# A change to a kernel

A Trainium2 kernel in Tile. Each change is traced through the code before it is run; then its result is given, and at the end why.

## The reference

~~~python
import numpy as np
import jax
import jax.numpy as jnp
def _softmax(x, axis=-1):
    return jax.nn.softmax(x, axis=axis)
def _gelu(x):
    return jax.nn.gelu(x, approximate=True)
def _silu(x):
    return jax.nn.silu(x)
def _sigmoid(x):
    return jax.nn.sigmoid(x)
def _layernorm(x, axis=-1, eps=1e-5):
    m = jnp.mean(x, axis=axis, keepdims=True)
    v = jnp.var(x, axis=axis, keepdims=True)
    return (x - m) / jnp.sqrt(v + eps)
def _scatter_add(tgt, idx, src, axis=0):
    return tgt.at[idx].add(src)
def _segment_sum(src, seg, n):
    return jax.ops.segment_sum(src, seg, n)
kernel_name = 'mk_adj_seq_d2_adj_512_3ed22e'
def setup_inputs(seed: int = 0):
    np.random.seed(seed)
    _w = jnp.asarray
    def _rec_inputs():
        import jax
        import jax.numpy as jnp
        _gk = jax.random.key(seed)
        x = 7.22e-05 + 1 * jax.random.normal(jax.random.fold_in(_gk, 1), (64, 256, 512), jnp.float32)
        _a = jax.random.bernoulli(jax.random.fold_in(_gk, 2), 0.03125, (64, 256, 256))
        _a = jnp.logical_or(_a, jnp.swapaxes(_a, -1, -2))
        _a = jnp.logical_or(_a, jnp.eye(256, dtype=bool))
        _af = _a.astype(jnp.float32)
        adj = _af
        return x, adj
    x, adj = _rec_inputs()
    def _L0_gnn_setup():
        import jax, jax.numpy as jnp
        import numpy as np
        BS, N, H = (8, 2048, 512)
        NEG_INF = -1000000000.0
        LEAKY_SLOPE = 0.01
        key = jax.random.key(seed)
        ks = jax.random.split(key, 8)
        feats = jax.random.normal(ks[0], (BS, N, H), dtype=jnp.float32)
        adj = jax.random.randint(ks[1], (BS, N, N), 0, 2).astype(jnp.float32)
        adj = jnp.maximum(adj, jnp.eye(N, dtype=jnp.float32)[None])
        s = 1.0 / np.sqrt(H)
        return {'feats': feats, 'adj_mat': adj, 'fc_w': jax.random.normal(ks[2], (H, H), dtype=jnp.float32) * s, 'fc_b': jax.random.normal(ks[3], (H,), dtype=jnp.float32) * s, 'q_w': jax.random.normal(ks[4], (1, H), dtype=jnp.float32) * s, 'q_b': jax.random.normal(ks[5], (1,), dtype=jnp.float32) * s, 'k_w': jax.random.normal(ks[6], (1, H), dtype=jnp.float32) * s, 'k_b': jax.random.normal(ks[7], (1,), dtype=jnp.float32) * s}
    _L0_gnn_all = _L0_gnn_setup()
    _L0_gnn_in = {k: v for k, v in _L0_gnn_all.items() if k in ('fc_w', 'fc_b', 'q_w', 'q_b', 'k_w', 'k_b', )}
    del _L0_gnn_all
    def _L1_gnn_setup():
        import jax, jax.numpy as jnp
        import numpy as np
        NUM_HEADS = 8
        EPS = 1e-09
        key = jax.random.key(seed)
        ks = jax.random.split(key, 8)
        B, N, D = (2, 2048, 512)
        s = 1.0 / np.sqrt(D)
        x = jax.random.normal(ks[0], (B, N, D), dtype=jnp.float32)
        adjacency = jax.random.uniform(ks[1], (B, N, N), dtype=jnp.float32)
        W_q = jax.random.normal(ks[2], (D, D), dtype=jnp.float32) * s
        W_k = jax.random.normal(ks[3], (D, D), dtype=jnp.float32) * s
        W_v = jax.random.normal(ks[4], (D, D), dtype=jnp.float32) * s
        b_q = jnp.zeros((D,), jnp.float32)
        b_k = jnp.zeros((D,), jnp.float32)
        b_v = jnp.zeros((D,), jnp.float32)
        w_g = jax.random.normal(ks[5], (2 * D,), dtype=jnp.float32) * (1.0 / np.sqrt(2 * D))
        b_g = jnp.zeros((), jnp.float32)
        return {'x': x, 'adjacency': adjacency, 'W_q': W_q, 'b_q': b_q, 'W_k': W_k, 'b_k': b_k, 'W_v': W_v, 'b_v': b_v, 'w_g': w_g, 'b_g': b_g}
    _L1_gnn_all = _L1_gnn_setup()
    _L1_gnn_in = {k: v for k, v in _L1_gnn_all.items() if k in ('W_q', 'b_q', 'W_k', 'b_k', 'W_v', 'b_v', 'w_g', 'b_g', )}
    del _L1_gnn_all
    return {
        "x": x,
        "adj": adj,
        "L0_gnn_fc_w": _L0_gnn_in["fc_w"],
        "L0_gnn_fc_b": _L0_gnn_in["fc_b"],
        "L0_gnn_q_w": _L0_gnn_in["q_w"],
        "L0_gnn_q_b": _L0_gnn_in["q_b"],
        "L0_gnn_k_w": _L0_gnn_in["k_w"],
        "L0_gnn_k_b": _L0_gnn_in["k_b"],
        "L1_gnn_W_q": _L1_gnn_in["W_q"],
        "L1_gnn_b_q": _L1_gnn_in["b_q"],
        "L1_gnn_W_k": _L1_gnn_in["W_k"],
        "L1_gnn_b_k": _L1_gnn_in["b_k"],
        "L1_gnn_W_v": _L1_gnn_in["W_v"],
        "L1_gnn_b_v": _L1_gnn_in["b_v"],
        "L1_gnn_w_g": _L1_gnn_in["w_g"],
        "L1_gnn_b_g": _L1_gnn_in["b_g"],
    }
def reference(x, adj, L0_gnn_fc_w, L0_gnn_fc_b, L0_gnn_q_w, L0_gnn_q_b, L0_gnn_k_w, L0_gnn_k_b, L1_gnn_W_q, L1_gnn_b_q, L1_gnn_W_k, L1_gnn_b_k, L1_gnn_W_v, L1_gnn_b_v, L1_gnn_w_g, L1_gnn_b_g):
    import jax
    import jax.numpy as jnp
    def _L0_gnn_ref(feats, adj_mat, fc_w, fc_b, q_w, q_b, k_w, k_b):
        import jax, jax.numpy as jnp
        import numpy as np
        BS, N, H = (8, 2048, 512)
        NEG_INF = -1000000000.0
        LEAKY_SLOPE = 0.01
        feat_proj = jnp.einsum('bnh,oh->bno', feats, fc_w) + fc_b
        q = jnp.einsum('bnh,oh->bno', feat_proj, q_w) + q_b
        k = jnp.einsum('bnh,oh->bno', feat_proj, k_w) + k_b
        logits = q + jnp.swapaxes(k, 2, 1)
        masked = logits + (1.0 - adj_mat) * NEG_INF
        masked = jnp.where(masked >= 0, masked, LEAKY_SLOPE * masked)
        atten = jax.nn.softmax(masked, axis=-1)
        out = jnp.einsum('bnm,bmh->bnh', atten, feat_proj)
        return out + feats
    def _L1_gnn_ref(x, adjacency, W_q, b_q, W_k, b_k, W_v, b_v, w_g, b_g):
        import jax, jax.numpy as jnp
        import numpy as np
        NUM_HEADS = 8
        EPS = 1e-09
        B, N, D = x.shape
        H = NUM_HEADS
        hd = D // H
        Q = (x @ W_q + b_q).reshape(B, N, H, hd)
        K = (x @ W_k + b_k).reshape(B, N, H, hd)
        V = (x @ W_v + b_v).reshape(B, N, H, hd)
        scores = jnp.einsum('bihd,bjhd->bhij', Q, K) / jnp.sqrt(jnp.float32(hd))
        a = x @ w_g[:D]
        c = x @ w_g[D:]
        soul_bias = a[:, :, None] + c[:, None, :] + b_g
        scores = scores + (soul_bias + jnp.log(adjacency + EPS))[:, None, :, :]
        attn = jax.nn.softmax(scores, axis=-1)
        out = jnp.einsum('bhij,bjhd->bihd', attn, V).reshape(B, N, D)
        return out + x
    x = _L0_gnn_ref(x, adj, L0_gnn_fc_w, L0_gnn_fc_b, L0_gnn_q_w, L0_gnn_q_b, L0_gnn_k_w, L0_gnn_k_b)
    x = _L1_gnn_ref(x, adj, L1_gnn_W_q, L1_gnn_b_q, L1_gnn_W_k, L1_gnn_b_k, L1_gnn_W_v, L1_gnn_b_v, L1_gnn_w_g, L1_gnn_b_g)
    return x
~~~

## The kernel

This version passes the check below. Parts that the changes do not touch are left out, as marked.

~~~python
from contextlib import ExitStack
import concourse.bass as bass
import concourse.tile as tile
from concourse import act_sets
from concourse import mybir
from concourse.bass import ts
from concourse.masks import make_identity
from concourse._compat import with_exitstack
F32 = mybir.dt.float32
I32 = mybir.dt.int32
AF = mybir.ActivationFunctionType
ALU = mybir.AluOpType
AX = mybir.AxisListType
ENGINES = {getattr(mybir.EngineType, e) for e in ("PE", "DVE", "Activation", "Pool", "SP")}
P = 128
# ... lines 16 to 38 left out
):
    nc = tc.nc
    NB, N, D = x.shape
    NH = 8
    HD = D // NH
    B = 32
    RS = P // 4
    NC = D // P
    TPG = N // P
    GP = 2
    T = GP * TPG
    TOK = GP * N
    NG = NB // GP
    SCALE = 1.0 / HD**0.5
    HALF = D // 2
# ... lines 54 to 67 left out
    def column(src, tag, pool=const, q=nc.sync):
        t = pool.tile([P, NC], F32, tag=tag, name=tag)
        q.dma_start(t, src.rearrange("(c p) -> p c", p=P))
        return t
    def row(src, tag, pool=const):
        n = src.shape[0]
        t = pool.tile([P, n], F32, tag=tag, name=tag)
        nc.sync.dma_start(t, src.unsqueeze(0).to_broadcast([P, n]))
        return t
    def weights(src, tag, pool):
        t = pool.tile([P, NC, D], F32, tag=tag, name=tag)
        nc.sync.dma_start(t, src.rearrange("(c p) d -> p c d", p=P))
        return t
    def transposed_weights(w, pool, psum, copy):
        t = pool.tile([P, NC, D], F32, tag="fcT", name="fcT")
        for hc in range(NC):
            pt = psum.tile([P, 512], F32, tag="bank", name=f"pfc_{hc}")
            for oc in range(NC):
                nc.tensor.transpose(pt[:, ts(oc, P)], w[:, oc, ts(hc, P)], ident)
            copy(t[:, hc, :], pt)
        return t
    wk_row = const.tile([P, D], F32, tag="wk_row", name="wk_row")
    wq_row = const.tile([P, D], F32, tag="wq_row", name="wq_row")
# ... lines 91 to 94 left out
    def fast():
        main = ExitStack()
        with main:
            one = main.enter_context(tc.tile_pool(name="one", bufs=1))
            wts = main.enter_context(tc.tile_pool(name="wts", bufs=1))
            two = main.enter_context(tc.tile_pool(name="two", bufs=2))
            four = main.enter_context(tc.tile_pool(name="four", bufs=4))
            six = main.enter_context(tc.tile_pool(name="six", bufs=6))
            ps = main.enter_context(
                tc.tile_pool(name="ps", bufs=4, space=bass.MemoryType.PSUM)
            )
            psc = main.enter_context(
                tc.tile_pool(name="psc", bufs=2, space=bass.MemoryType.PSUM)
            )
            def bank(name):
                return ps.tile([P, 512], F32, tag="bank", name=name)
            def pair(name):
                return psc.tile([P, 2, 512], F32, tag="pair", name=name)
            dram = main.enter_context(
                tc.tile_pool(name="dram", bufs=2, space=bass.MemoryType.DRAM)
            )
            drams = main.enter_context(
                tc.tile_pool(name="drams", bufs=4, space=bass.MemoryType.DRAM)
            )
            def load_adj(g):
                a_sb = one.tile([P, TPG, GP * N // B, B], F32, tag="adj", name=f"adj_{g}")
                src = af[ts(g, TOK), :].rearrange(
                    "(b r) (j q c) -> q r j b c", r=B, q=P // B, c=B
                )
                for q in range(P // B):
                    nc.sync.dma_start(a_sb[q * B : (q + 1) * B], src[q])
                return a_sb
            def load_x(g):
                x_sb = one.tile([P, T, D], F32, tag="x", name=f"x_{g}")
                nc.sync.dma_start(x_sb, xf[ts(g, TOK), :].rearrange("(t p) d -> p t d", p=P))
                return x_sb
            ones = const.tile([P, 2, RS], F32, tag="ones", name="ones")
# ... lines 132 to 139 left out
            fc_nat = one.tile([P, T, D], F32, tag="xT", name="fc_nat")
# ... lines 141 to 149 left out
            rows_1 = rows_of_chunks([b_q, b_v], "rows_1", "sms1")
# ... lines 151 to 157 left out
            def columns(rows, cols, name):
                n = rows.shape[0]
                pt = bank(name)
# ... lines 161 to 165 left out
            wgc_row = row(w_g[D : 2 * D], "wgc_row")
            def rows_of_x():
                pr = bank("rows_qk")[0:2, :]
# ... lines 169 to 173 left out
                rows = one.tile([2, D], F32, tag="junk", name="rows_qk_sb")
                nc.scalar.copy(rows, pr)
                return rows
            def spread_rows(rows):
                for n, dst in enumerate((wq_row, wk_row)):
                    pt = bank(f"row_{n}")
# ... lines 180 to 183 left out
                    nc.scalar.copy(dst, pt)
            def constant():
                both = two.tile([P, NC], F32, tag="c", name="qk_col")
                part = two.tile([P, 2, T], F32, tag="kq", name="qk_fcb")
                nc.vector.tensor_tensor(both, qw_col, kw_col, ALU.add)
                nc.vector.tensor_tensor(both, both, fcb_col, ALU.mult)
                nc.vector.tensor_reduce(part[:, 0, 0:1], both, AX.X, ALU.add)
                pk = bank("pk")
                nc.tensor.matmul(
                    pk[:, 0:1], lhsT=part[:, 0, 0:1].to_broadcast([P, P]), rhs=ones[:, 0, 0:1],
                    start=True, stop=True,
                )
                return lambda: nc.vector.scalar_tensor_tensor(
                    kqc, pk[:, 0:1], qb, kb, ALU.add, ALU.add
                )
            def constants_of_projections():
                pc = bank("pc")[:, 0:HALF]
                for c in range(NC):
                    for n, (w, o) in enumerate(((wq_sb, 0), (wq_sb, 1), (wv_sb, 0), (wv_sb, 1))):
                        nc.tensor.matmul(
                            pc[ts(n, RS), :], lhsT=fcb_col[:, c : c + 1].to_broadcast([P, RS]),
                            rhs=w[:, c, o * HALF : (o + 1) * HALF],
                            start=(c == 0), stop=(c == NC - 1), tile_position=(0, n * RS),
                            skip_group_check=True,
                        )
                rows = two.tile([P, HALF], F32, tag="xt", name="pc_rows")
                nc.scalar.copy(rows, pc)
                def add():
                    pt = bank("pct")
                    for m in range(2):
                        nc.tensor.transpose(pt[:, ts(m, P)], rows[:, ts(m, P)], ident)
                    cols = pt[:, 0 : 2 * P].rearrange("p (m n r) -> p n m r", m=2, r=RS)
                    for n, col in enumerate((bq_col, bq_col, bv_col, bv_col)):
                        half = col[:, ts(n % 2, 2)]
                        nc.vector.tensor_tensor(half, half, cols[:, n, :, 0], ALU.add)
                    nc.vector.tensor_tensor(bv_col, bv_col, fcb_col, ALU.add)
                return add
            def block(w, r, c):
                return w[:, 2 * r : 2 * r + 2, c * HALF : (c + 1) * HALF]
            def blocks_of_weights(w, name):
# ... lines 224 to 226 left out
                return [
                    lambda: nc.vector.tensor_tensor(s[:, 1], a11, a21, ALU.subtract),
                    lambda: nc.vector.tensor_tensor(a21, a21, a22, ALU.add),
# ... lines 230 to 239 left out
            def blocks_of_x1(xp, name):
# ... lines 241 to 254 left out
                def copy(n):
                    nc.scalar.copy(place(xc[:, n]), (given[0], given[2], given[3])[n])
                def moving(b):
                    return b.rearrange("p (a t c m) -> p c t a m", a=P // B, t=TPG, m=B)
                blocks = {n: by_chunks(s[:, m]) for n, m in ((5, 0), (6, 1), (7, 2), (4, 3))}
                for n, b in ((1, b11), (2, b21), (3, b22)):
                    blocks[n] = moving(b)
                copies = blocks | {n + 1: by_chunks(xc[:, n]) for n in range(3)}
                return blocks, copies, issue, copy
            class Product:
# ... lines 265 to 267 left out
                def add(self, n, dst, start):
                    a, b = a_w[self.a][n], self.b[n]
                    l, r = (b, a) if self.rows else (a, b)
                    for m in range(2):
                        for k in range(2):
                            o, lk, rk = dst[:, m], l[:, k], r[:, k]
# ... lines 274 to 277 left out
                            nc.tensor.matmul(
                                o, lhsT=lk[:, ts(m, P)] if len(lk.shape) == 2 else lk[:, m], rhs=rk,
                                start=(start and m == 0 and k == 0), stop=(m == 1 and k == 1),
                                skip_group_check=True,
                            )
                def fresh(self, n):
                    dst = bank(f"{self.name}_{n}").rearrange("p (m k) -> p m k", m=2)
                    self.add(n, dst, True)
                    return dst
                def read(self, dst, src, o):
                    if self.bias is None:
                        nc.scalar.copy(dst, src)
                        return
                    for m in range(2):
                        nc.scalar.activation(
                            dst[:, m], src[:, m], AF.Identity,
                            bias=self.bias[:, 2 * o + m : 2 * o + m + 1],
                        )
                def keep(self, src, o, n):
                    s = four.tile([P, 2, HALF], F32, tag="s", name=f"{self.name}_s{n}")
                    self.read(s, src, o)
                    return s
                def sum(self, o, k, src, s):
                    nc.vector.tensor_tensor(self.out(o, k), src, s, ALU.add)
                def p1(self):
                    self.r = self.fresh(1)
                def keep_1(self):
                    self.s1 = self.keep(self.r, 0, 1)
                def p2(self):
                    self.r1 = self.fresh(2)
                def sum_00(self):
                    self.sum(0, 0, self.r1, self.s1)
                def p6(self):
                    self.add(6, self.r, False)
                    self.s2 = self.keep(self.r, 1, 2)
                def p7(self):
                    self.r2 = self.fresh(7)
                def p5(self):
                    self.add(5, self.r, False)
                    self.s4 = self.keep(self.r, 1, 4)
                def sum_11(self):
                    self.sum(1, 1, self.r2, self.s4)
                def p3(self):
                    self.add(3, self.r, False)
                    self.read(self.out(0, 1), self.r, 0)
                def p4(self):
                    self.add(4, self.r2, False)
                def sum_10(self):
                    self.sum(1, 0, self.r2, self.s2)
            class Mixed(Product):
# ... lines 328 to 330 left out
                def keep(self, src, o, n):
                    k = n // 4
                    s = four.tile([P, 2, HALF], F32, tag="s", name=f"{self.name}_s{n}")
                    for m in range(2):
                        nc.scalar.mul(s[:, m], src[:, m], self.recip[:, TPG * k + m : TPG * k + m + 1])
                    nc.gpsimd.tensor_tensor(s, s, self.out(o, k), ALU.add)
                    return s
                def sum(self, o, k, src, s):
                    dst = self.out(o, k)
                    for m in range(2):
                        nc.vector.scalar_tensor_tensor(
                            dst[:, m], src[:, m], self.recip[:, TPG * k + m : TPG * k + m + 1],
                            s[:, m], ALU.mult, ALU.add,
                        )
                def p3(self):
                    self.add(3, self.r, False)
                def sum_01(self):
                    self.sum(0, 1, self.r, self.out(0, 1))
            def dot_rows(src, w_row, init, dst, name):
                junk = one.tile([P, D], F32, tag="junk", name=name)
                nc.vector.tensor_tensor_reduce(
                    out=junk, in0=src, in1=w_row, scale=1.0, scalar=init,
                    op0=ALU.mult, op1=ALU.add, accum_out=dst,
                )
            class Group:
                def __init__(self, g):
                    self.g = g
                    self.kq = two.tile([P, 2, T], F32, tag="kq", name=f"kq_{g}")
# ... lines 359 to 362 left out
                def dot_k(self, t):
                    dot_rows(
                        self.x[:, t, :], wk_row, kqc, self.kq[:, 0, t : t + 1], f"jk_{self.g}_{t}"
                    )
                def dot_q(self, t):
                    dot_rows(
                        self.x[:, t, :], wq_row, 0.0, self.kq[:, 1, t : t + 1], f"jq_{self.g}_{t}"
                    )
                def adjt(self):
                    g = self.g
                    self.am = two.tile([P, TPG, GP, N], F32, tag="am", name=f"am_{g}")
# ... lines 374 to 381 left out
                def queries(self):
                    pt = bank(f"qrow_{self.g}")
# ... lines 384 to 389 left out
                    nc.scalar.copy(self.qrow.rearrange("p n t -> p t n"), pt.rearrange("p (t n) -> p t n", t=T))
# ... lines 391 to 398 left out
                def weights(self, jc):
                    e = self.e0[:, jc].rearrange("p g i -> p (g i)")
                    for gr in range(GP):
                        t = gr * TPG + jc
                        eg = self.e0[:, jc, gr].rearrange("p (t n) -> p t n", t=TPG)
                        nc.vector.scalar_tensor_tensor(
                            eg, self.qrow[:, :, ts(gr, TPG)].rearrange("p n t -> p t n"),
                            self.kq[:, 0, t : t + 1], eg, ALU.add, ALU.add,
                        )
# ... lines 408 to 421 stand in the diff
                def recip(self):
                    pt = bank(f"rc_{self.g}")[:, 0:P]
                    nc.tensor.transpose(pt, self.sms, ident)
                    nc.vector.reciprocal(
                        recip0[:, self.g, :], pt.rearrange("p (t r) -> p t r", t=T)[:, :, 0]
                    )
                def mix(self, c):
                    g = self.g
                    if c == 0:
                        def of_tokens(src):
                            return lambda o, k: src[
# ... lines 433 to 436 left out
                        self.pf = Mixed(
                            f"pf_{g}", "fc", b, of_tokens(self.x), recip0[:, g, :]
                        )
                    y = bank(f"y_{g}_{c}")
                    for gr in range(GP):
                        for j in range(TPG):
                            nc.tensor.matmul(
# ... lines 444 to 446 left out
                                skip_group_check=True,
                            )
                    nc.scalar.copy(self.yT[:, c, :], y)
                def features_first(self):
                    g = self.g
                    xT = one.tile([P, NC, TOK], F32, tag="qT", name=f"xT_{g}")
                    fp = one.tile([P, T, D], F32, tag="v", name=f"fp_{g}")
                    for t in range(T):
                        pt = bank(f"xTp_{g}_{t}")
# ... lines 456 to 462 left out
                    fcT = transposed_weights(fc_nat, wts, ps, nc.scalar.copy)
                    for t in range(T):
                        self.dot_q(t)
                    def product(t):
                        pp = bank(f"fp_{g}_{t}")
# ... lines 468 to 472 left out
                        nc.scalar.copy(fp[:, t, :], pp)
# ... lines 474 to 495 left out
                    for t in range(T):
                        gr, ic = divmod(t, TPG)
                        po = bank(f"x1p_{g}_{t}")
# ... lines 499 to 505 left out
                        nc.vector.scalar_tensor_tensor(
                            self.x[:, t, :], po, recip0[:, g, t : t + 1], self.x[:, t, :],
                            ALU.mult, ALU.add,
# ... lines 509 to 512 left out
                def begin(self):
                    g = self.g
                    def to(dst):
                        return lambda o, k: block(dst, o, k)
# ... lines 517 to 520 left out
                    self.c = two.tile([P, T], F32, tag="c", name=f"c_{g}")
                    self.qT = one.tile([P, NC, TOK], F32, tag="qT", name=f"qT_{g}")
                    self.kT = one.tile([P, NC, TOK], F32, tag="kT", name=f"kT_{g}")
                    self.v = one.tile([P, T, D], F32, tag="v", name=f"v_{g}")
                    b, c, self.xsum, self.copy = blocks_of_x1(self.x1T, f"t1b_{g}")
                    self.pv = Product(f"pv_{g}", "v", c, to_v, True)
                    self.pq = Product(f"pq_{g}", "q", b, to(self.qT), False, bq_col)
                    self.pk = Product(f"pk_{g}", "k", b, to(self.kT), False)
                def send(self, o, k):
                    x1 = self.x[:, TPG * k : TPG * (k + 1), o * HALF : (o + 1) * HALF]
                    xt = two.tile([P, TPG * HALF], F32, tag="xt", name=f"xt_{self.g}_{o}{k}")
                    nc.vector.transpose(
                        xt.rearrange("p (q n m) -> p n q m", q=P // B, m=B), x1
                    )
                    d = drams.tile([P, TPG * HALF], F32, tag="x1", name=f"xd_{self.g}_{o}{k}")
                    nc.sync.dma_start(d, xt)
# ... lines 537 to 547 stand in the diff
                        nc.tensor.transpose(pt[:, ts(c, P)], self.x[:, t, ts(c, P)], ident)
                    for f in range(2):
                        x1T = self.x1T[:, f, t // TPG].rearrange(
                            "p (a t c m) -> p t c a m", a=P // B, t=TPG, m=B
                        )
                        nc.scalar.copy(
                            x1T[:, t % TPG],
                            pt[:, ts(f, HALF)].rearrange("p (c a m) -> p c a m", c=2, m=B),
                        )
                def keys(self, t):
                    dot_rows(
                        self.x[:, t, :], wgc_row, 0.0, self.c[:, t : t + 1], f"jc_{self.g}_{t}"
                    )
                def residual(self, gr):
                    self.xv = one.tile([P, NC, N], F32, tag="oTs", name=f"xv_{self.g}_{gr}")
# ... lines 563 to 567 left out
                            )[:, c % 2],
                            AF.Identity,
                            bias=bv_col[:, c : c + 1],
                        )
                def turn_residual(self, gr):
                    if gr == 0:
                        self.xb = {}
                    self.xb[gr] = two.tile([P, NC * N], F32, tag="xb", name=f"xb_{self.g}_{gr}")
                    nc.vector.transpose(self.xb[gr], self.xv.rearrange("p c i -> p (c i)"))
# ... lines 577 to 583 stand in the diff
                        for pr in range(2):
                            for par in range(2):
                                rows = slice(par * HD, (par + 1) * HD)
                                nc.tensor.matmul(
                                    sc[:, par, pr, :],
                                    lhsT=self.kT[rows, 2 * hg + pr, ts(t, P)],
                                    rhs=self.qT[rows, 2 * hg + pr, ts(gr, N)],
                                    start=True,
                                    stop=True,
                                )
                        if g == NG - 1 and u == 3:
                            if jc == 0:
                                last = one.tile([P, 2, 2, 2, N], F32, tag="x", name="e_last")
                            e = last[:, jc]
                        else:
                            e = six.tile([P, 2, 2, N], F32, tag="e", name=f"e_{g}_{u}_{jc}")
                        nc.scalar.activation(e, sc, AF.Exp, bias=self.c[:, t : t + 1], scale=SCALE)
                        self.e[u, jc] = e
                def factor(self, u, jc):
                    ef = self.e[u, jc].rearrange("p a b i -> p (a b) i")
                    nc.vector.tensor_tensor(
                        ef, ef,
                        self.am[:, jc, u // 2, :].unsqueeze(1).to_broadcast([P, 4, N]), ALU.mult,
                    )
                def both(self, u):
                    self.esum[u] = two.tile([P, 2, 2, N], F32, tag="es", name=f"es_{self.g}_{u}")
                    nc.vector.tensor_tensor(self.esum[u], self.e[u, 0], self.e[u, 1], ALU.add)
                def attend(self, gr):
                    g = self.g
                    self.oTs[gr] = one.tile([P, 2, 512], F32, tag="oTs", name=f"oTs_{g}_{gr}")
                    for hg in range(2):
                        po = bank(f"oT_{g}_{gr}_{hg}")
                        oT = po.rearrange("p (r i) -> p r i", r=2)
                        for pr in range(2):
                            for jc in range(TPG):
                                for par in range(2):
                                    h = 4 * hg + 2 * pr + par
                                    nc.tensor.matmul(
                                        oT[par * HD : (par + 1) * HD, pr, :],
                                        lhsT=self.v[:, gr * TPG + jc, ts(h, HD)],
                                        rhs=self.e[2 * gr + hg, jc][:, par, pr, :],
                                        start=(jc == 0),
                                        stop=(jc == TPG - 1),
                                    )
                        nc.scalar.copy(self.oTs[gr][:, hg, :], po)
                def parts(self, u):
                    g, (gr, hg), nb = self.g, divmod(u, 2), NC * N // B
                    if hg == 0:
                        self.part = two.tile([P, 2, nb], F32, tag="part", name=f"part_{g}_{gr}")
                    pool, tag = ((two, "osb"), (one, "e0"), (one, "e0"), (one, "adj"))[u]
                    turned = pool.tile([P, NC * N], F32, tag=tag, name=f"est_{g}_{u}")
                    nc.vector.transpose(turned, self.esum[u].rearrange("p a b i -> p (a b i)"))
                    nc.vector.tensor_reduce(
                        self.part[:, hg, :], turned.rearrange("p (m c) -> p m c", c=B),
                        AX.X, ALU.add,
                    )
                def totals(self, gr, dst):
                    half = NC * N // B // 2
                    for par in range(2):
                        nc.tensor.matmul(
                            dst[par * HD : (par + 1) * HD, :].rearrange("p (a m) -> p a m", a=2),
                            lhsT=every, rhs=self.part[:, :, par * half : (par + 1) * half],
                            start=True, stop=True, skip_group_check=True,
# ... lines 647 to 652 stand in the diff
                def ratios(self, gr):
                    self.rs = recip1[:, self.g % NR, gr]
                    nc.vector.reciprocal(self.rs.rearrange("p m b -> p (m b)"), self.tot)
                def sums_1(self, gr):
                    g = self.g
                    sm = bank(f"sm_{g}_{gr}")[:, 0:N]
                    for hg in range(2):
                        for n in range(4):
                            nc.tensor.matmul(
                                sm[ts(n, RS), :], lhsT=ones[:, hg, :],
                                rhs=self.esum[2 * gr + hg][:, n // 2, n % 2, :],
                                start=(hg == 0), stop=(hg == 1), tile_position=(0, n * RS),
                                skip_group_check=True,
                            )
                    self.sms1[gr] = two.tile([P, N], F32, tag="xt", name=f"sms1_{g}_{gr}")
                    nc.scalar.copy(self.sms1[gr], sm)
                def sums_of_e(self, gr):
                    g = self.g
                    sm = bank(f"sm_{g}_{gr}")[:, 0:N]
                    for hg in range(2):
                        for jc in range(TPG):
                            for n in range(4):
                                nc.tensor.matmul(
                                    sm[ts(n, RS), :], lhsT=ones[:, hg, :],
                                    rhs=self.e[2 * gr + hg, jc][:, n // 2, n % 2, :],
                                    start=(hg == 0 and jc == 0), stop=(hg == 1 and jc == TPG - 1),
                                    tile_position=(0, n * RS), skip_group_check=True,
                                )
                    self.sms1[gr] = two.tile([P, N], F32, tag="xt", name=f"sms1_{g}_{gr}")
# ... lines 682 to 689 stand in the diff
                    nc.vector.reciprocal(rc, self.st.rearrange("p (b c) -> p c b", c=B)[:, 0:2, :])
                    rs = recip1[:, g % NR, gr].rearrange("p (h n) b -> p h n b", h=2)
                    nc.vector.tensor_copy(rs, rc.unsqueeze(2).to_broadcast([P, 2, 2, nb]))
                    for q in range(4):
                        m = q ^ 1
                        nc.vector.tensor_copy(
                            rs[q * B : (q + 1) * B, :, m % 2, :], rc[m * B : (m + 1) * B]
                        )
# ... lines 698 to 704 stand in the diff
                            [P, NC * nb, B]
# ... lines 706 to 720 stand in the diff
                            blocks, blocks,
                            self.rs[:, ts(hg, 2)].rearrange("p n b -> p (n b)").unsqueeze(2).to_broadcast(
                                [P, 2 * nb, B]
                            ), ALU.mult,
                        )
                        nc.vector.tensor_tensor(o, o, self.xb[gr][:, ts(hg, 512)], ALU.add)
                    self.store(gr, 2 * (nc.sync, nc.scalar) if gr else 4 * (nc.sync,))
                def store(self, gr, queues=4 * (nc.sync,)):
# ... lines 729 to 735 stand in the diff
                n0, n1 = (hi - lo) * T, (hi - lo) * GP * NC * N // B
                ok = one.tile([P, n0 + n1], F32, tag="junk", name=f"ok_{name}")
                for src, a, b in ((recip0[:, lo:hi].rearrange("p g t -> p (g t)"), 0, n0),
                                  (recip1[:, lo % NR : lo % NR + hi - lo].rearrange(
                                      "p g a h b -> p (g a h b)"), n0, n0 + n1)):
                    nc.vector.tensor_scalar(ok[:, a:b], src, R_LOW, None, ALU.is_ge)
                    nc.vector.scalar_tensor_tensor(
                        ok[:, a:b], src, R_HIGH, ok[:, a:b], ALU.is_le, ALU.mult
                    )
                okp = const.tile([P, 1], F32, tag=f"okp_{name}", name=f"okp_{name}")
                nc.vector.tensor_reduce(okp, ok, AX.X, ALU.min)
                if "all" in checked:
                    nc.vector.tensor_tensor(okp, okp, checked["all"], ALU.min)
# ... lines 749 to 756 stand in the diff
                check()
                F("mix:0 mix:1 ysum:0 recip")
                D("divide:1")
                A("parts:0 residual:1")
                F("mix:2 mix:3 ysum:1 ysum:2 ysum:3")
                D("complete:1 store:1")
                F("pf.p1 pf.keep_1 pf.p2 pf.p6 pf.sum_00 begin send:0:0 fetch:0:0")
                A("turn_residual:1 parts:1")
                F("pf.p7 pf.p5")
# ... lines 766 to 774 stand in the diff
                in_range(NG - NR // 2, NG, "last")
                pk = bank("pok")
                nc.tensor.transpose(pk[0:1, 0:P], checked["all"], ident)
                def flag_ready():
                    oks = one.tile([1, 2], F32, tag="oks", name="oks")
                    nc.vector.tensor_reduce(oks[:, 0:1], pk[0:1, 0:P], AX.X, ALU.min)
                    nc.vector.tensor_copy(flag, oks[:, 0:1])
                return flag_ready
            checked, sm0 = {}, {}
            def step(d, a, f, n, check):
                def of(group):
                    def issue(pieces):
                        for piece in pieces.split():
                            name, *args = piece.split(":")
                            if group is None:
# ... lines 790 to 793 left out
                                target = getattr(group, part)
                            getattr(target, name)(*map(int, args))
                    return issue
                D, A, F, X = of(d), of(a), of(f), of(n)
                X("load_adj")
                if a is not None:
                    attention_and_layer_0(D, A, F, X, check)
                else:
                    f.features_first()
# ... lines 803 to 814 stand in the diff
                X("dot_k:0 dot_k:1")
                F("pk.sum_11")
# ... lines 817 to 823 stand in the diff
                    F("residual:1 turn_residual:1")
                    F("pv.p2 scores:0 pv.p6 pv.sum_00 factor:0:0 factor:0:1 scores:1 both:0 pv.p7")
                    F("factor:1:0 factor:1:1 both:1 scores:2 pv.p5 sums_1:0 scores:3 pv.sum_11")
                    F("ratios_t:0 ratios_r:0 factor:2:0 factor:2:1 pv.p3 pv.p4 factor:3:0 pv.sum_10")
                    F("factor:3:1 attend:0 finish:0 sums_of_e:1 attend:1")
                    F("ratios_t:1 ratios_r:1 finish:1")
                    check_ranges()()
                    return
                X("add_eps")
                F("pv.p2 pv.p6")
                X("weights:0")
                F("pv.sum_00 pv.p7 pv.p5")
                X("weights:1")
                A("parts:3")
            with tc.manual_schedule(engines=ENGINES):
                f = Group(0)
                f.x, f.a = x_0, adj_0
                warm = bank("warm")
# ... lines 842 to 847 left out
                for g in range(NG):
                    n = Group(g + 1) if g + 1 < NG else None
                    def check():
                        if d is not None and (d.g % NR == NR - 1 or d.g == NG - NR // 2 - 1):
# ... lines 852 to 854 left out
    def general(pool):
        w = dict(
            fcb_row=row(fc_b, "fcb_row", pool), bv_row=row(b_v, "bv_row", pool),
            wga_row=row(w_g[0:D], "wga_row", pool), wgc_row=row(w_g[D : 2 * D], "gwgc_row", pool),
# ... lines 859 to 865 left out
        with tc.tile_pool(name="gwps", bufs=2, space=bass.MemoryType.PSUM) as wps:
            fcT = transposed_weights(fc_nat, pool, wps, nc.vector.tensor_copy)
        with tc.For_i(0, NG, 1) as g, ExitStack() as stack:
            one = stack.enter_context(tc.tile_pool(name="gone", bufs=1))
            ps = stack.enter_context(
                tc.tile_pool(name="gps", bufs=4, space=bass.MemoryType.PSUM)
            )
            def bank(name):
                return ps.tile([P, 512], F32, tag="gbank", name=name)
# ... lines 875 to 877 left out
            x_sb = tile_of([T, D], "gx")
# ... lines 879 to 881 left out
            def transposed(src, name):
                dst = tile_of([NC, TOK], name)
                for c in range(NC):
                    pt = bank(f"{name}p{c}")
                    for t in range(T):
                        nc.tensor.transpose(pt[:, ts(t, P)], src[:, t, ts(c, P)], ident)
                    nc.vector.tensor_copy(dst[:, c, :], pt)
                return dst
            def product(dst, lhsT, rhs):
                for c in range(NC):
                    nc.tensor.matmul(
                        dst, lhsT=lhsT(c), rhs=rhs(c), start=(c == 0), stop=(c == NC - 1)
                    )
            def dots(src, w_row, init, name):
                dst = tile_of([T], name)
                for t in range(T):
                    junk = tile_of([D], "gjunk")
                    nc.vector.tensor_tensor_reduce(
                        out=junk, in0=src[:, t, :], in1=w_row, scale=1.0, scalar=init,
                        op0=ALU.mult, op1=ALU.add, accum_out=dst[:, t : t + 1],
                    )
                return dst
            def as_row(col, name):
                pt = bank(f"{name}p")
# ... lines 906 to 909 left out
                dst = tile_of([TOK], name)
                nc.vector.tensor_copy(dst, pt)
                return dst
# ... lines 913 to 920 left out
            fpg = tile_of([T, D], "gfp")
            e0 = tile_of([T, N], "ge0")
            sm = tile_of([T], "gsm")
            neg = tile_of([T, N], "gneg")
            nc.vector.tensor_scalar(neg, a_sb, 1.0, 1e9, ALU.subtract, ALU.mult)
            for t in range(T):
                pf = bank(f"gpf{t}")
                product(pf, lambda c: xT[:, c, ts(t, P)], lambda c: fcT[:, c, :])
                nc.vector.tensor_tensor(fpg[:, t, :], pf, w["fcb_row"], ALU.add)
                e = e0[:, t, :]
                nc.vector.scalar_tensor_tensor(
                    e, krow[:, ts(t // TPG, N)], qcol[:, t : t + 1], neg[:, t, :],
                    ALU.add, ALU.add,
                )
                nc.vector.scalar_tensor_tensor(e, e, 0.01, e, ALU.mult, ALU.max)
                softmax(e, sm[:, t : t + 1])
            nc.vector.reciprocal(sm, sm)
            e0T = tile_of([TPG, TOK], "ge0T")
            for j in range(TPG):
                pt = bank(f"gpe{j}")
# ... lines 941 to 943 left out
            x1 = tile_of([T, D], "gx1")
            for t in range(T):
                po = bank(f"gpo{t}")
# ... lines 947 to 951 left out
                nc.vector.scalar_tensor_tensor(
                    x1[:, t, :], po, sm[:, t : t + 1], x_sb[:, t, :], ALU.mult, ALU.add
# ... lines 954 to 960 left out
            for t in range(T):
                nc.vector.scalar_tensor_tensor(
                    bm[:, t, :], crow[:, ts(t // TPG, N)], acol[:, t : t + 1], bm[:, t, :],
                    ALU.add, ALU.add,
# ... lines 965 to 967 left out
            for dst, wt, b, s in (
                (qT, w["wq_sb"], w["bq_col"], SCALE), (kT, w["wk_sb"], w["bk_col"], 1.0)
            ):
                for dc in range(NC):
                    pp = bank(f"gpp{dc}")
                    product(pp, lambda c: wt[:, c, ts(dc, P)], lambda c: x1T[:, c, :])
                    nc.vector.tensor_scalar(
                        dst[:, dc, :], pp, b[:, dc : dc + 1], s, ALU.add, ALU.mult
                    )
            v = tile_of([T, D], "gv")
            for t in range(T):
                pp = bank(f"gpv{t}")
                product(pp, lambda c: x1T[:, c, ts(t, P)], lambda c: w["wv_sb"][:, c, :])
                nc.vector.tensor_tensor(v[:, t, :], pp, w["bv_row"], ALU.add)
            og = tile_of([T, D], "gog")
            for t in range(T):
                j0 = (t // TPG) * TPG
                for h in range(NH):
                    rows = slice((h % 2) * HD, (h % 2 + 1) * HD)
                    sc = bank(f"gsc{t}_{h}")
# ... lines 988 to 992 left out
                    nc.vector.tensor_tensor(e, sc[:, 0:N], bm[:, t, :], ALU.add)
# ... lines 994 to 996 left out
                    pt = bank(f"get{t}_{h}")
# ... lines 998 to 1001 left out
                    o = bank(f"go{t}_{h}")
# ... lines 1003 to 1007 left out
                    nc.vector.scalar_tensor_tensor(
                        og[:, t, ts(h, HD)], o[:, 0:HD], s1, x1[:, t, ts(h, HD)],
                        ALU.mult, ALU.add,
# ... lines 1011 to 1014 left out
    fine = nc.values_load(flag[0:1, 0:1], min_val=0, max_val=1,
                          skip_runtime_bounds_check_because="it is a product of comparisons")
    with tc.If(fine == 0):
        with tc.tile_pool(name="gw", bufs=1) as pool:
# ... lines 1019 to 1048 left out
~~~

## The check

Each version is built for the chip and then run in the instruction-level simulator with its race detector on. The run must end, and the outputs must be finite and agree with the reference within bounds. A version can fail by a data race, a semaphore race, a deadlock, NaN or inf, wrong values, a read of memory that it has not written, or a refusal by the build. The simulator fills memory that was never written with NaN and refuses most reads of bytes that still belong to an earlier tile. Tile gives a tile its slot at its first write; tiles of one tag take their slots in the order in which the code first writes them, while other ready work may be reordered; a deadlock over slots is found when the kernel is built.

## Change 1, to the kernel above

~~~diff
--- before.py
+++ after.py
@@ -408,14 +408,16 @@
                     nc.vector.scalar_tensor_tensor(e, e, 0.01, e, ALU.mult, ALU.max)
                     nc.scalar.activation(e, e, AF.Exp)
                 def sums(self):
-                    sm0["bank"] = bank(f"sm0_{self.g}")
-                    sm = sm0["bank"][:, 0:P]
+                    sm = sm0.pop("bank", None)
+                    begun = sm is not None
+                    sm = (sm if begun else bank(f"sm0_{self.g}"))[:, 0:P]
                     for jc in range(TPG):
                         for t in range(T):
                             gr, ic = divmod(t, TPG)
                             nc.tensor.matmul(
                                 sm[ts(t, RS), :], lhsT=ones[:, 0, :], rhs=self.e0[:, jc, gr, ts(ic, P)],
-                                start=(jc == 0), stop=(jc == TPG - 1), tile_position=(0, t * RS),
+                                start=(jc == 0 and not begun), stop=(jc == TPG - 1),
+                                tile_position=(0, t * RS), skip_group_check=True,
                             )
                     self.sms = one.tile([P, P], F32, tag="sms", name=f"sms_{self.g}")
                     nc.scalar.copy(self.sms, sm)
@@ -537,11 +539,13 @@
                     self.d[o, k] = d
                 def fetch_by_act(self, o, k):
                     self.fetch(o, k, nc.scalar)
-                def fetch(self, o, k, queue=nc.sync):
+                def fetch_by_both(self, o, k):
+                    self.fetch(o, k, two_queues=True)
+                def fetch(self, o, k, queue=nc.sync, two_queues=False):
                     src = self.d[o, k].rearrange("(a r) (q n) -> q r a n", r=B, q=P // B)
                     dst = self.x1T[:, o, k].rearrange("(q r) (a n) -> q r a n", r=B, a=P // B)
                     for q in range(P // B):
-                        queue.dma_start(dst[q], src[q])
+                        (nc.scalar if two_queues and q % 2 else queue).dma_start(dst[q], src[q])
                 def x1t(self, t):
                     pt = bank(f"x1Tp_{self.g}_{t}")
                     for c in range(NC):
@@ -577,7 +581,7 @@
                 def scores(self, u):
                     g, (gr, hg) = self.g, divmod(u, 2)
                     if u == 0:
-                        self.e, self.esum, self.oTs, self.sms1 = {}, {}, {}, {}
+                        self.e, self.esum, self.oTs, self.sms1, self.osb = {}, {}, {}, {}, {}
                     for jc in range(TPG):
                         t = gr * TPG + jc
                         sc = pair(f"sc_{g}_{u}_{jc}").rearrange("p a (b i) -> p a b i", b=2)
@@ -647,6 +651,7 @@
                         )
                     self.tot = dst
                 def totals_1(self):
+                    sm0["bank"] = bank(f"tot_{self.g}_1")
                     self.totals(1, sm0["bank"][:, P : P + NC * N // B])
                 def totals_0(self):
                     self.totals(0, bank(f"tot_{self.g}_0")[:, 0 : NC * N // B])
@@ -682,8 +687,8 @@
                     nc.scalar.copy(self.sms1[gr], sm)
                 def turn(self, gr):
                     g = self.g
-                    self.osb = two.tile([P, NC * N], F32, tag="osb", name=f"osb_{g}_{gr}")
-                    nc.vector.transpose(self.osb, self.oTs[gr].rearrange("p a i -> p (a i)"))
+                    self.osb[gr] = two.tile([P, NC * N], F32, tag="osb", name=f"osb_{g}_{gr}")
+                    nc.vector.transpose(self.osb[gr], self.oTs[gr].rearrange("p a i -> p (a i)"))
                 def ratios_r(self, gr):
                     g, nb = self.g, N // B
                     rc = two.tile([P, 2, nb], F32, tag="rc", name=f"rc_{g}_{gr}")
@@ -698,7 +703,7 @@
                     self.rs = recip1[:, g % NR, gr]
                 def divide(self, gr):
                     nb, rs = N // B, self.rs
-                    blocks = self.osb.rearrange("p (m c) -> p m c", c=B)
+                    blocks = self.osb[gr].rearrange("p (m c) -> p m c", c=B)
                     nc.vector.tensor_tensor(
                         blocks, blocks,
                         rs.rearrange("p m b -> p (m b)").unsqueeze(2).to_broadcast(
@@ -706,15 +711,15 @@
                         ), ALU.mult,
                     )
                 def complete(self, gr):
-                    nc.vector.tensor_tensor(self.osb, self.osb, self.xb[gr], ALU.add)
+                    nc.vector.tensor_tensor(self.osb[gr], self.osb[gr], self.xb[gr], ALU.add)
                 def ratios_t(self, gr):
                     self.st = one.tile([P, N], F32, tag="sms1", name=f"st_{self.g}_{gr}")
                     nc.vector.transpose(self.st, self.sms1[gr])
                 def finish(self, gr):
                     g, nb = self.g, N // B
-                    self.osb = two.tile([P, NC * N], F32, tag="osb", name=f"osb_{g}_{gr}")
+                    self.osb[gr] = two.tile([P, NC * N], F32, tag="osb", name=f"osb_{g}_{gr}")
                     for hg in range(2):
-                        o = self.osb[:, ts(hg, 512)]
+                        o = self.osb[gr][:, ts(hg, 512)]
                         blocks = o.rearrange("p (m c) -> p m c", c=B)
                         nc.vector.transpose(o, self.oTs[gr][:, hg, :])
                         nc.vector.tensor_tensor(
@@ -729,7 +734,7 @@
                     dst = of[ts(self.g * GP + gr, N), :].rearrange(
                         "(b r) (n q c) -> q r n b c", r=B, q=P // B, c=B
                     )
-                    src = self.osb.rearrange("p (n b c) -> p n b c", n=NC, c=B)
+                    src = self.osb[gr].rearrange("p (n b c) -> p n b c", n=NC, c=B)
                     for q in range(P // B):
                         queues[q].dma_start(dst[q], src[q * B : (q + 1) * B])
             def in_range(lo, hi, name):
@@ -749,8 +754,8 @@
                 checked["all"] = okp
             def attention_and_layer_0(D, A, F, X, check):
                 A("pv.sum_11 scores:0")
+                D("totals_1")
                 F("sums")
-                D("totals_1")
                 A("scores:1 pv.p3 pv.p4 factor:0:0 factor:0:1")
                 D("ratios:1")
                 A("both:0 factor:1:0 pv.sum_10 factor:1:1 both:1")
@@ -766,9 +771,9 @@
                 A("scores:2 attend:0 totals_0 scores:3 factor:2:0 factor:2:1")
                 F("pf.sum_11 send:1:1 fetch:1:1")
                 A("ratios:0 turn:0 factor:3:0")
-                F("pf.p3 pf.sum_01 send:0:1 fetch:0:1")
+                F("pf.p3 pf.sum_01 send:0:1")
                 A("factor:3:1")
-                F("pq.p1 pq.keep_1 pf.p4 pf.sum_10 send:1:0 fetch:1:0")
+                F("pq.p1 pq.keep_1 fetch_by_both:0:1 pf.p4 pf.sum_10 send:1:0 fetch:1:0")
                 A("attend:1 both:2 both:3")
                 F("pk.p1 pk.keep_1")
             def check_ranges():
@@ -803,12 +808,16 @@
                     F("pq.p1 pq.keep_1 pk.p1 pk.keep_1")
                 F("xsum:0 xsum:1 xsum:2 pq.p6 keys:2 keys:3 keys:0 keys:1")
                 X("load_x")
-                A("divide:0 complete:0 store:0")
-                F("pq.p7 xsum:3")
+                A("divide:0")
+                F("pq.p7 xsum:3 pq.p2 pq.sum_00")
                 A("turn:1")
-                F("pq.p2 pq.sum_00 pq.p5 pk.p2 pq.sum_11 copy:0 pq.p3 copy:1 copy:2 pk.sum_00 pq.p4")
+                F("pq.p5 pk.p2 pq.sum_11 copy:0 pq.p3 copy:1 copy:2 pk.sum_00")
+                A("complete:0 store:0")
+                F("pq.p4")
                 X("dot_q:0")
                 A("parts:2")
+                if n is None:
+                    A("parts:3")
                 F("pq.sum_10")
                 X("dot_q:1 dot_q:2 dot_q:3 spread adjt")
                 F("pk.p6 pk.p7 pk.p5 residual:0")
@@ -817,7 +826,6 @@
                 X("dot_k:2 dot_k:3")
                 F("turn_residual:0 pv.p1 pv.keep_1 pk.p3 pk.p4 pk.sum_10")
                 if n is None:
-                    A("parts:3")
                     if a is not None:
                         a.totals(1, bank("tot_last")[:, 0 : NC * N // B])
                     A("ratios:1 divide:1 complete:1 store:1")
~~~

### Trace

1. The hunks in order.
- `sums`: takes `sm0.pop("bank", None)` if present, and then drops `start` (`start=(jc == 0 and not begun)`); adds `skip_group_check=True`. Touches PSUM tag "bank", columns 0:128.
- `fetch_by_both` and `fetch`: q = 1, 3 can be issued from `nc.scalar`. Touches DRAM tag "x1" and `x1T`.
- `scores`: `self.osb` becomes a dict at u == 0.
- `totals_1`: allocates the bank `tot_{g}_1` itself and writes columns 128:160 (`NC * N // B` = 4·256/32 = 32).
- `turn`, `divide`, `complete`, `finish`, `store`: index `self.osb[gr]`, tag "osb" in `two`.
- `totals_1` moves ahead of `sums`.
- `fetch:0:1` moves behind `pq.keep_1` as `fetch_by_both:0:1`.
- In `step`: `pq.p2 pq.sum_00` move ahead of `turn:1`; `complete:0 store:0` move behind `turn:1` and `pk.sum_00`.
- `parts:3` of the last step moves up, directly behind `parts:2`.

2. Does `sums` without `start` add onto stale PSUM? `totals` issues two matmuls, par = 0 on partitions 0:64 and par = 1 on 64:128, each `start=True`. The Trainium skill, PSUM — Partial Sum Buffer, states that a first matmul clears the written-bits of the whole 2 KiB bank on the quadrants it writes, and that a later matmul without the flag overwrites where the bit is clear. Both halves together clear all four quadrants and set bits on columns 128:160 only. `sums` then runs jc = 0, t = 0..3 on quadrant t, columns 0:128: bits clear, so it overwrites. jc = 1 finds them set and adds. Columns 128:160 are untouched, so `ratios:1` reads intact totals. The same page states that matmuls start and complete in program order, and `totals` is the tile's first writer under `manual_schedule`. The sum is right.

3. When is `begun` false? With d = None, `D("totals_1")` does nothing and `pop` returns None, so a fresh bank gets `start` at jc = 0. A leftover entry cannot arise in the printed lines: each `totals_1` is followed at once by the `pop`. `features_first` is partly left out; if it calls `sums`, the dict is empty there. `tot_last` uses `a.totals` directly, without `sm0`.

4. Bank slots (bufs = 4). One bank is still taken at this point of the sequence, between `scores:0` and `pv.p3`; only its first writer differs. Its readers remain the ScalarE copy and `ratios:1`, two engines on one bank of one tile, as Tile serializes. `totals_1` reads `self.part`, written by `parts:3` at the end of the earlier step.

5. `pq.p2` ahead of `pq.p5`? Product 2 reads block b21 of `x1T`, product 1 is already kept in `s1`. `sum_00` reads `r1` and `s1`, both made by then, and writes `qT` block (0, 0). Banks held: `pq.r`, `pk.r`, `pq.r2`, and `pq.r1` until `sum_00`. `pk.p2` takes the fourth slot after `sum_00` released it; `pq.sum_00` was also ahead of `pk.p2` before. The relative order among F pieces `p7 xsum:3 p2 sum_00 p5 pk.p2 ...` is identical to the old one, so tag "s" (bufs = 4) sees the same sequence. Only A pieces slid between them.

6. Tag "osb", two slots, middle trip. Writes in code order: `est_{g}_0` (`parts:0`), `osb_{g}_0` (`turn:0`), `osb_{g}_1` (`turn:1`), then `est_{g+1}_0`.
- `est_g_0` is read by its reduce at once and released.
- `turn:0` needs a slot: `osb_{g-1}_1` was stored at `D("complete:1 store:1")`, earlier.
- `turn:1`: `osb_g_0` is now still live, `est_g_0` is released, so the second slot is free.
- `est_{g+1}_0` in the next step: `osb_g_1` is live until `complete:1 store:1`, which comes after `parts:0`; `osb_g_0` was stored at `complete:0 store:0` in the step before, so a slot frees without a later VectorE instruction.
At most two are live, and no cycle forms.

7. The dict. `scores:0` of group a runs at the head of `attention_and_layer_0`, before `turn:0`. In the last step `F("... scores:0 ...")` precedes `finish:0`. `divide:1` of d reads `d.osb[1]`, set at `turn:1`. If left-out lines 359 to 362 set `osb`, `scores` replaces it anyway. `divide:0` uses `self.rs` from `ratios:0`, unmoved.

8. Delayed `complete:0` and tag "xb" (`two`). `xb_a_0` and `xb_a_1` are live. The next allocation is `F("turn_residual:0 ...")`, which stands after `complete:0` in both versions. `residual:0` takes tag "oTs", released by `turn:1` earlier. Nothing between the old and new place writes `xb[0]` or `osb[0]`.

9. Delayed `fetch:0:1`: does `pq.p1` read `x1T[:, 0, 1]`? In the passing order `pq.p1 pq.keep_1` precede `fetch:1:0`, so product 1 needs neither a sum over all blocks nor block (1, 0). The printed map gives `(1, b11), (2, b21), (3, b22)`, with sums only for 4 to 7. The lines that bind b11 are left out. The index o is the feature half, the contraction side, and k the token half. `Product` forms C00 from products 1 and 2, and shares product 1 through 6, 5 and 3 into `out(0, 1)`, which is the Winograd form with product 1 = A11·B11 and product 2 = A12·B21. B21 is then (o = 1, k = 0), B22 (1, 1), and B11 (0, 0), fetched at `fetch:0:0`. Block (0, 1) enters through `xsum`, issued after the fetch. `pk.p1` follows it as well.

10. Legality of the new queue. `fetch_by_act` already passes `nc.scalar`, and the Trainium skill, DMA: Bandwidth & Descriptors, names ACT as a queue for plain copies. The four `dst[q]` are disjoint 32-partition ranges. The reads depend on the `d` tile written by `send:0:1`, a pool tile whose semaphores Tile generates. On ScalarE the DMA issue waits for `send:0:1`, which is earlier in every queue. `d[0, 1]` is read before the next group's sends. The parser calls `fetch_by_both(0, 1)`, matching its signature.

11. Earlier `parts:3` in the last step. It reads `esum[3]` from `both:3`, already issued, writes `part[:, 1]` of the tile made by `parts:2` just before, and allocates tag "adj" in `one`. The prior "adj" tile belongs to group f, since `X("load_adj")` is void with n = None. In an ordinary step `load_adj` takes that slot at the step's head, so the readers of f's tile (`adjt` and its neighbours) were issued in the previous step. The following X pieces are void. The move also frees tag "es" earlier than `both:0` needs it, which removes pressure.

12. Weighing. No fault was found in the printed lines. The riskiest new access is the accumulation in `sums` without `start`, closed by `start=True` on both halves in `totals` with disjoint columns 0:128 and 128:160. Second is the delayed fetch, closed by product 1 using b11. What remains is a check on groups or a slot cycle in left-out lines, neither indicated. The version is expected to pass.

Verdict before the run: it passes the check (chance of passing: 82 in 100).

### Result

The version passed the check. It also gave the right result on a Trainium2 chip.

## Why change 1 passed

A near version gave wrong values:

~~~text
output 0 (64, 256, 512): relative error 2.173e+01 (under 2e-2 is asked for); farthest at (46, 161, 415): -6804.9326171875 for -0.1825999617576599
~~~

From that version to this one (the hunks that bear on the fault; 4 others are left out):

~~~diff
--- before.py
+++ after.py
@@ -580,5 +582,5 @@
                     g, (gr, hg) = self.g, divmod(u, 2)
                     if u == 0:
-                        self.e, self.esum, self.oTs, self.sms1 = {}, {}, {}, {}
+                        self.e, self.esum, self.oTs, self.sms1, self.osb = {}, {}, {}, {}, {}
                     for jc in range(TPG):
                         t = gr * TPG + jc
@@ -686,6 +688,6 @@
                 def turn(self, gr):
                     g = self.g
-                    self.osb = two.tile([P, NC * N], F32, tag="osb", name=f"osb_{g}_{gr}")
-                    nc.vector.transpose(self.osb, self.oTs[gr].rearrange("p a i -> p (a i)"))
+                    self.osb[gr] = two.tile([P, NC * N], F32, tag="osb", name=f"osb_{g}_{gr}")
+                    nc.vector.transpose(self.osb[gr], self.oTs[gr].rearrange("p a i -> p (a i)"))
                 def ratios_r(self, gr):
                     g, nb = self.g, N // B
@@ -710,5 +712,5 @@
                     )
                 def complete(self, gr):
-                    nc.vector.tensor_tensor(self.osb, self.osb, self.xb[gr], ALU.add)
+                    nc.vector.tensor_tensor(self.osb[gr], self.osb[gr], self.xb[gr], ALU.add)
                 def ratios_t(self, gr):
                     self.st = one.tile([P, N], F32, tag="sms1", name=f"st_{self.g}_{gr}")
@@ -733,5 +735,5 @@
                         "(b r) (n q c) -> q r n b c", r=B, q=P // B, c=B
                     )
-                    src = self.osb.rearrange("p (n b c) -> p n b c", n=NC, c=B)
+                    src = self.osb[gr].rearrange("p (n b c) -> p n b c", n=NC, c=B)
                     for q in range(P // B):
                         queues[q].dma_start(dst[q], src[q * B : (q + 1) * B])
~~~

The rule comes from the code: a Python attribute names whichever tile was bound last when an instruction is traced. The change moves `complete:0 store:0` behind `turn:1`, so both graphs' "osb" tiles are live at once. `self.osb[gr] = two.tile(...)` in `turn`, with `self.osb[gr]` in `complete` and `store`, keeps each graph on its own tile. The pool `two` has two slots for them.

The near version kept a single `self.osb`, which `turn:1` rebinds. `complete:0` then adds `xb[0]` to graph 1's tile, before `divide:1` has scaled it, and `store:0` sends that tile to graph 0's rows. The divided tile of graph 0 is never stored.

The message fits this. Batch 46 is g = 23, gr = 0 under `self.g * GP + gr`, and -6804.93 for -0.18 is likely a weighted sum not yet divided by its softmax total. The message names no instruction, and the fix of `osb` alone was not run. The original kernel also had one `self.osb`. There `A("divide:0 complete:0 store:0")` stood before `A("turn:1")`, so the name still pointed at graph 0's tile.

The other risk, `sums` without `start`, is closed by `start=True` on both partition halves in `totals`. The Trainium skill, PSUM — Partial Sum Buffer, states that this clears the bank's written-bits. The chip run gave the right result.

The trace in hindsight. The forecast was right. Step 11 was false in one point: the "adj" tile before the moved `parts:3` is not group f's, but the `est` tile that `A("parts:3")` allocated under tag "adj" at the end of the previous step. Its reduce releases it there, so the slot is free all the same. Steps 6 to 8 decided it: two live "osb" tiles in two slots, and nothing writing `osb[0]` before the delayed `complete:0`. They did not state that `turn:1` would rebind an unindexed `self.osb`. Step 12 ranked `sums` and the delayed fetch as riskiest, while the near version broke at `osb`. Steps 3 (a void `D` with d = None), 9 (the binding of b11, inferred from the Winograd form) and 11 (the readers of the "adj" tile) rested on left-out lines. The pass settles those for this version, along with step 12's doubts about a check on groups and a slot cycle.

To carry over. When a change moves a consumer such as `complete:0 store:0` past a later call that allocates a tile into the same Python attribute, check which tile the name holds at the new place. Then check that the tag has a slot for each tile now live.
